# A change to a kernel

A Trainium2 kernel in raw Bass. Each change is traced through the code before it is run; then its result is given, and at the end why.

## The inputs

From the reference program:

~~~python
kernel_name = 'mk_seq_postln_d1_jaxref_r8_74b03e'
~~~

The reference program's inputs, by name, type and shape:

~~~text
L0_attn_x: float32 [8, 1024, 128]
L0_attn_Wq: float32 [128, 128]
L0_attn_bq: float32 [128]
L0_attn_Wk1: float32 [128, 128]
L0_attn_bk1: float32 [128]
L0_attn_Wk2: float32 [128, 128]
L0_attn_bk2: float32 [128]
L0_attn_Wv1: float32 [128, 128]
L0_attn_bv1: float32 [128]
L0_attn_Wv2: float32 [128, 128]
L0_attn_bv2: float32 [128]
L0_attn_g1: float32 [16]
L0_attn_g2: float32 [16]
L0_attn_g3: float32 [16]
L0_attn_g4: float32 [16]
L0_attn_ln_g: float32 [128]
L0_attn_ln_b: float32 [128]
L0_attn_Wo: float32 [128, 128]
L0_attn_bo: float32 [128]
L0_ffn_router_w: float32 [8, 128]
L0_ffn_router_b: float32 [8]
L0_ffn_w1: float32 [8, 128, 512]
L0_ffn_b1: float32 [8, 512]
L0_ffn_w2: float32 [8, 512, 128]
L0_ffn_b2: float32 [8, 128]
L0_ffn_gamma: float32 [128]
L0_ffn_beta: float32 [128]
~~~

## The kernel

This version passes the check below.

~~~python
from contextlib import ExitStack
import concourse.bass as bass
from concourse import mybir
BATCHES, SEQ, C, HEADS, FF = 8, 1024, 128, 16, 512
HEAD = C // HEADS
EPS = 1e-5
TILE = 128
SEQ_TILES = SEQ // TILE
TILES = 4
GROUP = TILES * TILE
SEQ_GROUPS = SEQ // GROUP
GROUPS = BATCHES * SEQ_GROUPS
FCH = FF // 128
XW = C + 2
PERIOD = 4
def build(nc, x, Wq, bq, Wk1, bk1, Wk2, bk2, Wv1, bv1, Wv2, bv2, g1, g2, g3, g4, ln_g, ln_b, Wo, bo,
          w1, b1, w2, b2, gamma, beta, out):
    f32 = mybir.dt.float32
    ALU = mybir.AluOpType
    ACT = mybir.ActivationFunctionType
    x_v = x.rearrange("b (p t) c -> b p t c", t=SEQ_TILES)
    out_v = out.rearrange("b (p t) c -> b p t c", t=SEQ_TILES)
    ctx = ExitStack()
    with ctx:
        def sb(name, shape):
            return ctx.enter_context(nc.sbuf_tensor(name, shape, f32))
        def bank(name):
            return ctx.enter_context(nc.psum_tensor(name, [128, 512], f32))
        def sem(name):
            return ctx.enter_context(nc.semaphore(name))
        ident = sb("ident", [128, 128])
        ones = sb("ones", [128, 128])
        center = sb("center", [128, 128])
        inv_c = sb("inv_c", [128, 1])
        head_mask = sb("head_mask", [128, 128])
        w_raw = sb("w_raw", [128, 6, 128])
        AqT = sb("AqT", [128, XW])
        Ak = sb("Ak", [128, 2, 128])
        Av = sb("Av", [128, 3, 128])
        WoT = sb("WoT", [128, 128])
        Wog = sb("Wog", [128, 128])
        bv_rows = sb("bv_rows", [128, 3, 128])
        nbv_rows = sb("nbv_rows", [128, 2, 128])
        cols = sb("cols", [128, 4])
        gcols = sb("gcols", [128, 4])
        gmask = sb("gmask", [128, 4, 128])
        lnb_wide = sb("lnb_wide", [128, 128])
        bo_rows = sb("bo_rows", [128, 128])
        u_rows = sb("u_rows", [128, 128])
        w1_sb = sb("w1_sb", [128, FF])
        b1_sb = sb("b1_sb", [128, FCH])
        w2_sb = sb("w2_sb", [128, FCH, C])
        b2_rows = sb("b2_rows", [128, C])
        gamma_rows = sb("gamma_rows", [128, C])
        beta_rows = sb("beta_rows", [128, C])
        eps_col = sb("eps_col", [128, 1])
        X = [sb(f"X{i}", [128, SEQ_TILES, XW]) for i in range(2)]
        G_sb = sb("G_sb", [128, XW])
        E_sb = sb("E_sb", [128, 2, 128])
        V_sb = sb("V_sb", [128, 2, 128])
        S_sb = sb("S_sb", [128, 2, 128])
        gv = sb("gv", [128, 2, 128])
        T_sb = sb("T_sb", [128, 2, 128])
        S12 = sb("S12", [128, 128])
        S12g = sb("S12g", [128, 2, 128])
        M_half = sb("M_half", [128, 128])
        M_sb = sb("M_sb", [128, 128])
        PT_sb = sb("PT_sb", [128, XW])
        P_sb = sb("P_sb", [128, XW])
        xT = sb("xT", [128, GROUP])
        zT = sb("zT", [128, GROUP])
        zT_sq = sb("zT_sq", [128, GROUP])
        xu = [sb(f"xu{i}", [128, TILES, C]) for i in range(2)]
        std1 = sb("std1", [128, TILES])
        rstd1 = sb("rstd1", [128, TILES])
        y1 = sb("y1", [128, TILES, C])
        st2 = sb("st2", [128, TILES // 2, 6])
        std2 = sb("std2", [128, TILES])
        rstd2 = sb("rstd2", [128, TILES])
        x1 = sb("x1", [128, TILES, C])
        x1T = sb("x1T", [128, GROUP])
        x1b2 = [sb(f"x1b2{i}", [128, TILES, C]) for i in range(2)]
        x1beta = [sb(f"x1beta{i}", [128, TILES, C]) for i in range(2)]
        hT = sb("hT", [128, FCH, GROUP])
        y2 = sb("y2", [128, TILES, C])
        st3 = sb("st3", [128, TILES // 2, 6])
        std3 = sb("std3", [128, TILES])
        rstd3 = sb("rstd3", [128, TILES])
        y2n = sb("y2n", [128, TILES, C])
        y2g = sb("y2g", [128, TILES, C])
        y3 = sb("y3", [128, TILES, C])
        st4 = sb("st4", [128, TILES // 2, 6])
        std4 = sb("std4", [128, TILES])
        rstd4 = sb("rstd4", [128, TILES])
        res = sb("res", [128, TILES, C])
        xT_ps = bank("xT_ps")
        z_ps = bank("z_ps")
        y_ps = bank("y_ps")
        x1T_ps = bank("x1T_ps")
        up_ps = [bank("up_ps0"), bank("up_ps1")]
        down_ps = bank("down_ps")
        prep_ps = bank("prep_ps")
        var_ps = z_ps[:, 0:TILES]
        w_loaded = sem("w_loaded")
        rows_loaded = sem("rows_loaded")
        x_loaded = [sem("x_loaded0"), sem("x_loaded1")]
        stored = sem("stored")
        const_set = sem("const_set")
        consts = sem("consts")
        w_turned = sem("w_turned")
        w_ready = sem("w_ready")
        u_done = sem("u_done")
        masks_ready = sem("masks_ready")
        gram_done = sem("gram_done")
        ev_done = sem("ev_done")
        s_done = sem("s_done")
        pt_done = sem("pt_done")
        p_done = sem("p_done")
        xT_done = sem("xT_done")
        z_done = sem("z_done")
        y_done = sem("y_done")
        x1T_done = sem("x1T_done")
        up_done = sem("up_done")
        down_done = sem("down_done")
        G_out = sem("G_out")
        PT_out = sem("PT_out")
        P_out = sem("P_out")
        xT_out = sem("xT_out")
        z_out = sem("z_out")
        std1_out = sem("std1_out")
        std2_out = sem("std2_out")
        std3_out = sem("std3_out")
        std4_out = sem("std4_out")
        x1T_out = sem("x1T_out")
        relu_out = sem("relu_out")
        EV_out = sem("EV_out")
        S_out = sem("S_out")
        r1_out = sem("r1_out")
        y1_out = sem("y1_out")
        st2_out = sem("st2_out")
        r2_out = sem("r2_out")
        x1_out = sem("x1_out")
        y2_out = sem("y2_out")
        st3_out = sem("st3_out")
        r3_out = sem("r3_out")
        y2n_out = sem("y2n_out")
        st4_out = sem("st4_out")
        r4_out = sem("r4_out")
        res_out = sem("res_out")
        xu_out = sem("xu_out")
        sq_out = sem("sq_out")
        m_step = sem("m_step")
        M_out = sem("M_out")
        x1b2_out = sem("x1b2_out")
        x1beta_out = sem("x1beta_out")
        y2g_out = sem("y2g_out")
        y3_out = sem("y3_out")
        def wait(eng, s, value):
            if isinstance(value, int) and value <= 0:
                return
            eng.wait_ge(s, value)
        def two(stats, k):
            return stats[:, :, k:6:3]
        def pairs(t, i):
            return t[:, 2 * i:2 * i + 2, :].rearrange("p t c -> p c t")
        def rows(t, n=TILES):
            return t.unsqueeze(1).to_broadcast([128, n, 128])
        class Step:
            def __init__(self, c, i=None):
                self.c, self.i = c, i
                self.s = c % PERIOD
                self.n = c if i is None else i * PERIOD + c
                def has(k):
                    return i is not None or 0 <= c + k < GROUPS
                self.cur, self.prev, self.nxt, self.nxt2 = has(0), has(-1), has(1), has(2)
                self.prep = c % 2 == 0 and has(2)
                self.gram = c % 2 == 1 and has(3)
            def seq(self, k):
                q = (self.c + k) // SEQ_GROUPS
                return q if self.i is None else self.i * (PERIOD // SEQ_GROUPS) + q
            def slot(self, k):
                return ((self.s + k) // SEQ_GROUPS) % 2
            def loads(self, k):
                q = (self.c + k) // PERIOD + 1
                return 16 * q if self.i is None else (self.i + q) * 16
        def run_steps(eng, body):
            first, loops = 1, (GROUPS - 4) // PERIOD
            for c in range(-2, first):
                body(Step(c))
            with eng.Fori(0, loops) as i:
                for c in range(first, first + PERIOD):
                    body(Step(c, i))
            for c in range(first + loops * PERIOD, GROUPS + 1):
                body(Step(c))
        ROWS = 16 * (5 + 3 + 4 + 4 + 3)
        block = ctx.enter_context(nc.Block())
        @block.sync
        def _(sp):
            def load_x(b, slot):
                sp.dma_start(X[slot][:, :, 0:C], x_v[b, :, :, :]).then_inc(x_loaded[slot], 16)
            load_x(0, 0)
            for i, w in enumerate((Wq, Wk1, Wk2, Wv1, Wv2, Wo)):
                sp.dma_start(w_raw[:, i, :], w[:, :]).then_inc(w_loaded, 16)
            load_x(1, 1)
            def pair(b, last):
                for k in range(2):
                    if not last:
                        wait(sp, xu_out, (b + k) * 2 + 2)
                        wait(sp, xT_done, (b + k) * 2 + 2)
                        sp.dma_start(X[k][:, :, 0:C],
                                     x_v[b + (k + 2), :, :, :] if isinstance(b, int) else
                                     x_v[bass.ds(b + (k + 2), 1), :, :, :].rearrange("o p t c -> (o p) t c")
                                     ).then_inc(x_loaded[k], 16)
                    for g in range(SEQ_GROUPS):
                        n = (b + k) * 2 + g
                        wait(sp, res_out, n + 1)
                        o = (out_v[b + k, :, :, :] if isinstance(b, int) else
                             out_v[bass.ds(b + k, 1), :, :, :].rearrange("o p t c -> (o p) t c"))
                        sp.dma_start(o[:, g * TILES:(g + 1) * TILES, :], res[:, :, :]).then_inc(stored, 16)
            with sp.Fori(0, BATCHES // 2 - 1) as i:
                pair(i * 2, False)
            pair(BATCHES - 2, True)
            sp.wait_ge(stored, 16 * GROUPS)
        @block.gpsimd
        def _(pool):
            def columns(dst, v):
                pool.dma_start(dst, v.rearrange("(p o) -> p o", o=1)).then_inc(rows_loaded, 16)
            def spread(dst, v):
                pool.dma_start(dst, v.rearrange("(o c) -> o c", o=1).to_broadcast([128, C])).then_inc(rows_loaded, 16)
            pool.memset(ident[:, :], 0.0).then_inc(const_set, 1)
            pool.memset(head_mask[:, :], 1.0).then_inc(const_set, 1)
            pool.memset(ones[:, :], 1.0)
            pool.memset(center[:, :], -1.0 / C)
            pool.memset(inv_c[:, :], 1.0 / C)
            pool.memset(eps_col[:, :], EPS)
            pool.memset(AqT[:, C + 1:XW], 0.0)
            for i in range(2):
                pool.memset(X[i][:, :, C:C + 1], 1.0)
                pool.memset(X[i][:, :, C + 1:XW], 0.0)
            pool.wait_ge(const_set, 2)
            pool.affine_select(out=ident[:, :], in_=ident[:, :], compare_op=ALU.not_equal, fill=1.0, base=0,
                               pattern=[[-1, 128]], channel_multiplier=1).then_inc(consts, 1)
            columns(cols[:, 0:1], bk1)
            columns(cols[:, 1:2], bk2)
            columns(cols[:, 2:3], ln_g)
            columns(cols[:, 3:4], ln_b)
            columns(AqT[:, C:C + 1], bq)
            for i, v in enumerate((bv1, bv2, bv1)):
                spread(bv_rows[:, i, :], v)
            for i, g in enumerate((g1, g3, g4, g2)):
                pool.dma_start(gcols[:, i:i + 1],
                               g.rearrange("(h o) -> h o", o=1).to_broadcast([HEADS, HEAD])).then_inc(rows_loaded, 16)
            spread(bo_rows[:, :], bo)
            spread(b2_rows[:, :], b2[0, :])
            spread(gamma_rows[:, :], gamma)
            spread(beta_rows[:, :], beta)
            with nc.allow_non_contiguous_dma(reason="b1 by columns, once"):
                pool.dma_start(b1_sb[:, :], b1[0, :].rearrange("(k p) -> p k", p=128)).then_inc(rows_loaded, 16)
            pool.dma_start(w1_sb[:, :], w1[0, :, :]).then_inc(rows_loaded, 16)
            pool.dma_start(w2_sb[:, :, :], w2[0, :, :].rearrange("(k p) c -> p k c", p=128)).then_inc(rows_loaded, 16)
            blocks = head_mask[:, :].rearrange("p (h j) -> p h j", j=HEAD)
            pool.affine_select(out=blocks, in_=blocks, compare_op=ALU.is_ge, fill=0.0, base=0,
                               pattern=[[-HEAD, HEADS], [0, HEAD]], channel_multiplier=1).then_inc(const_set, 1)
            pool.wait_ge(const_set, 3)
            pool.affine_select(out=blocks, in_=blocks, compare_op=ALU.is_ge, fill=0.0, base=HEAD - 1,
                               pattern=[[HEAD, HEADS], [0, HEAD]], channel_multiplier=-1).then_inc(consts, 1)
            pool.wait_ge(consts, 2)
            pool.wait_ge(masks_ready, 1)
            def prepare(b1_):
                wait(pool, S_out, b1_)
                wait(pool, pt_done, b1_ - 1)
                k = (b1_ - 1) * 4
                pool.tensor_tensor(gv[:, :, :], V_sb[:, :, :], gmask[:, 0:2, :], ALU.mult).then_inc(m_step, 1)
                pool.tensor_tensor(S12[:, :], S_sb[:, 0, :], S_sb[:, 1, :], ALU.mult).then_inc(m_step, 1)
                wait(pool, m_step, k + 2)
                pool.tensor_tensor(T_sb[:, :, :], S_sb[:, :, :], gv[:, :, :], ALU.mult).then_inc(m_step, 1)
                pool.tensor_tensor(S12g[:, :, :], rows(S12[:, :], 2), gmask[:, 2:4, :], ALU.mult).then_inc(m_step, 1)
                wait(pool, m_step, k + 4)
                pool.tensor_tensor(M_half[:, :], T_sb[:, 0, :], T_sb[:, 1, :], ALU.add).then_inc(M_out, 1)
                wait(pool, M_out, b1_ * 2 - 1)
                pool.tensor_tensor(M_sb[:, :], M_half[:, :], S12g[:, 0, :], ALU.add).then_inc(M_out, 1)
            def body(st):
                n, s = st.n, st.s
                if st.prev:
                    wait(pool, y2n_out, n)
                    wait(pool, y3_out, n - 1)
                    pool.tensor_tensor(y2g[:, :, :], y2n[:, :, :], rows(gamma_rows[:, :]), ALU.mult).then_inc(y2g_out, 1)
                    wait(pool, y2g_out, n)
                    wait(pool, st4_out, n - 1)
                    wait(pool, x1beta_out, n)
                    pool.tensor_tensor(y3[:, :, :], y2g[:, :, :], x1beta[(s - 1) % 2][:, :, :], ALU.add).then_inc(y3_out, 1)
                if st.nxt:
                    wait(pool, z_out, n + 2)
                    wait(pool, y_done, n + 1)
                    pool.tensor_tensor(zT_sq[:, :], zT[:, :], zT[:, :], ALU.mult).then_inc(sq_out, 1)
                if st.prep:
                    prepare(st.seq(2) + 1)
                if st.nxt2:
                    m = n + 2
                    slot, g = st.slot(2), s % 2
                    wait(pool, x_loaded[slot], st.loads(2))
                    wait(pool, y1_out, m - 1)
                    pool.tensor_tensor(xu[s % 2][:, :, :], X[slot][:, g * TILES:(g + 1) * TILES, 0:C],
                                       rows(u_rows[:, :]), ALU.add).then_inc(xu_out, 1)
                if st.nxt:
                    m = n + 1
                    wait(pool, x1_out, m + 1)
                    wait(pool, y2_out, m - 1)
                    pool.tensor_tensor(x1b2[(s + 1) % 2][:, :, :], x1[:, :, :], rows(b2_rows[:, :]), ALU.add).then_inc(x1b2_out, 1)
                    wait(pool, y3_out, m - 1)
                    pool.tensor_tensor(x1beta[(s + 1) % 2][:, :, :], x1[:, :, :], rows(beta_rows[:, :]), ALU.add).then_inc(x1beta_out, 1)
            run_steps(pool, body)
        @block.scalar
        def _(act):
            def turned(k, dst, src):
                act.wait_ge(w_turned, k)
                act.activation(dst, src, ACT.Copy).then_inc(w_ready, 1)
            turned(1, Ak[:, 0, :], y_ps[:, 0:128])
            turned(2, Ak[:, 1, :], x1T_ps[:, 0:128])
            turned(3, Av[:, 0, :], up_ps[0][:, 0:128])
            turned(4, Av[:, 1, :], up_ps[1][:, 0:128])
            turned(5, WoT[:, :], down_ps[:, 0:128])
            act.wait_ge(consts, 1)
            act.wait_ge(rows_loaded, ROWS)
            act.activation(lnb_wide[:, :], ones[:, :], ACT.Copy, scale=cols[:, 3:4]).then_inc(w_ready, 1)
            act.wait_ge(w_ready, 5)
            act.activation(Wog[:, :], WoT[:, :], ACT.Copy, scale=cols[:, 2:3]).then_inc(w_ready, 1)
            def std(src, dst, done, scale):
                act.activation(dst[:, :], src, ACT.Sqrt, bias=eps_col[:, :], scale=scale).then_inc(done, 1)
            def relu(st, k):
                n = st.n
                wait(act, up_done, n * FCH + (k + 1))
                act.activation(hT[:, k, :], up_ps[k % 2][:, :], ACT.Relu, bias=b1_sb[:, k:k + 1]).then_inc(relu_out, 1)
            def body(st):
                n, s = st.n, st.s
                if st.c == -2:
                    act.wait_ge(gram_done, 1)
                    act.activation(G_sb[:, :], prep_ps[:, 0:XW], ACT.Copy).then_inc(G_out, 1)
                if st.cur:
                    relu(st, 0)
                if st.prev:
                    wait(act, st3_out, n)
                    wait(act, r3_out, n - 1)
                    std(two(st3, 2), std3, std3_out, 1.0 / C)
                if st.cur:
                    relu(st, 1)
                if st.nxt:
                    m = n + 1
                    wait(act, z_done, m + 1)
                    wait(act, y_done, m)
                    wait(act, sq_out, m)
                    act.activation(zT[:, :], z_ps[:, :], ACT.Identity, bias=P_sb[:, C:C + 1]).then_inc(z_out, 1)
                if st.cur:
                    relu(st, 2)
                    relu(st, 3)
                if st.nxt:
                    wait(act, y_done, n + 2)
                    wait(act, r1_out, n + 1)
                    std(var_ps, std1, std1_out, 1.0)
                if st.nxt:
                    wait(act, st2_out, n + 2)
                    wait(act, r2_out, n + 1)
                    std(two(st2, 2), std2, std2_out, 1.0 / C)
                if st.prev:
                    wait(act, st4_out, n)
                    wait(act, r4_out, n - 1)
                    std(two(st4, 2), std4, std4_out, 1.0 / C)
                if st.prep:
                    b = st.seq(2)
                    wait(act, pt_done, b + 1)
                    wait(act, p_done, b)
                    act.activation(PT_sb[:, :], prep_ps[:, 0:XW], ACT.Copy).then_inc(PT_out, 1)
                    wait(act, p_done, b + 1)
                    wait(act, z_done, b * 2)
                    act.activation(P_sb[:, 0:C + 1], prep_ps[:, 0:C + 1], ACT.Copy).then_inc(P_out, 1)
                if st.nxt2:
                    m = n + 2
                    wait(act, xT_done, m + 1)
                    wait(act, z_done, m)
                    act.activation(xT[:, :], xT_ps[:, :], ACT.Copy).then_inc(xT_out, 1)
                if st.nxt:
                    m = n + 1
                    wait(act, x1T_done, m + 1)
                    wait(act, up_done, m * FCH)
                    act.activation(x1T[:, :], x1T_ps[:, :], ACT.Copy).then_inc(x1T_out, 1)
                if st.gram:
                    b = st.seq(3)
                    wait(act, gram_done, b + 1)
                    wait(act, ev_done, b)
                    wait(act, EV_out, b)
                    act.activation(G_sb[:, :], prep_ps[:, 0:XW], ACT.Copy).then_inc(G_out, 1)
            run_steps(act, body)
        @block.vector
        def _(dve):
            dve.wait_ge(consts, 1)
            dve.wait_ge(w_loaded, 16 * 6)
            dve.wait_ge(rows_loaded, ROWS)
            dve.tensor_tensor(AqT[:, 0:C], w_raw[:, 0, :], ident[:, :], ALU.add)
            dve.tensor_tensor(center[:, :], center[:, :], ident[:, :], ALU.add)
            dve.tensor_scalar(nbv_rows[:, :, :], bv_rows[:, 1:3, :], float(SEQ), None, ALU.mult)
            dve.wait_ge(consts, 2)
            for i in range(4):
                dve.tensor_scalar(gmask[:, i, :], head_mask[:, :], gcols[:, i:i + 1], 1.0 / (SEQ * SEQ), ALU.mult, ALU.mult)
            dve.wait_ge(w_ready, 4)
            for i in range(2):
                dve.tensor_tensor(Ak[:, i, :], Ak[:, i, :], ident[:, :], ALU.add)
            dve.tensor_tensor(Av[:, 2, :], Av[:, 0, :], ident[:, :], ALU.add)
            dve.tensor_tensor(Av[:, 1, :], Av[:, 1, :], ident[:, :], ALU.add)
            dve.tensor_tensor(Av[:, 0, :], Av[:, 0, :], ident[:, :], ALU.add)
            dve.wait_ge(u_done, 1)
            dve.tensor_tensor(u_rows[:, :], xT_ps[:, 0:C], bo_rows[:, :], ALU.add).then_inc(masks_ready, 1)
            def stats(t, st, done):
                for i in range(TILES // 2):
                    last = dve.bn_stats(st[:, i, :], pairs(t, i))
                last.then_inc(done, 1)
            def normalize(dst, src, st, rstd, done):
                for t in range(TILES):
                    last = dve.tensor_scalar(dst[:, t, :], src[:, t, :], st[:, t // 2, 3 * (t % 2) + 1:3 * (t % 2) + 2],
                                             rstd[:, t:t + 1], ALU.subtract, ALU.mult)
                last.then_inc(done, 1)
            def body(st):
                n, s = st.n, st.s
                if st.prev:
                    wait(dve, down_done, n)
                    wait(dve, x1b2_out, n)
                    dve.tensor_tensor(y2[:, :, :], down_ps[:, :].rearrange("p (t c) -> p t c", c=C),
                                      x1b2[(s - 1) % 2][:, :, :], ALU.add).then_inc(y2_out, 1)
                    wait(dve, y2_out, n)
                    stats(y2, st3, st3_out)
                if st.prep:
                    b = st.seq(2)
                    wait(dve, ev_done, b + 1)
                    wait(dve, s_done, b)
                    wait(dve, M_out, b * 2)
                    dve.scalar_tensor_tensor(out=E_sb[:, :, :].rearrange("p j c -> p (j c)"),
                                             in0=bv_rows[:, 0:2, :].rearrange("p j c -> p (j c)"),
                                             scalar=G_sb[:, C:C + 1], in1=prep_ps[:, 0:256],
                                             op0=ALU.mult, op1=ALU.add)
                    dve.tensor_tensor(V_sb[:, :, :].rearrange("p j c -> p (j c)"), prep_ps[:, 256:512],
                                      nbv_rows[:, :, :].rearrange("p j c -> p (j c)"), ALU.add).then_inc(EV_out, 1)
                if st.prev:
                    wait(dve, std3_out, n)
                    dve.reciprocal(rstd3[:, :], std3[:, :]).then_inc(r3_out, 1)
                    wait(dve, r3_out, n)
                    wait(dve, y2g_out, n - 1)
                    normalize(y2n, y2, st3, rstd3, y2n_out)
                if st.prep:
                    b = st.seq(2)
                    wait(dve, EV_out, b + 1)
                    wait(dve, s_done, b + 1)
                    for j in range(2):
                        last = dve.scalar_tensor_tensor(out=S_sb[:, j, :], in0=V_sb[:, 1 - j, :],
                                                        scalar=cols[:, j:j + 1],
                                                        in1=prep_ps[:, j * 128:(j + 1) * 128],
                                                        op0=ALU.mult, op1=ALU.add)
                    last.then_inc(S_out, 1)
                if st.nxt:
                    m = n + 1
                    wait(dve, std1_out, m + 1)
                    dve.reciprocal(rstd1[:, :], std1[:, :]).then_inc(r1_out, 1)
                    wait(dve, r1_out, m + 1)
                    wait(dve, y_done, m + 1)
                    wait(dve, xu_out, m + 1)
                    for t in range(TILES):
                        last = dve.scalar_tensor_tensor(out=y1[:, t, :], in0=y_ps[:, t * C:(t + 1) * C],
                                                        scalar=rstd1[:, t:t + 1], in1=xu[(s + 1) % 2][:, t, :],
                                                        op0=ALU.mult, op1=ALU.add)
                    last.then_inc(y1_out, 1)
                    wait(dve, y1_out, m + 1)
                    stats(y1, st2, st2_out)
                if st.prev:
                    wait(dve, y3_out, n)
                    stats(y3, st4, st4_out)
                if st.nxt:
                    m = n + 1
                    wait(dve, std2_out, m + 1)
                    dve.reciprocal(rstd2[:, :], std2[:, :]).then_inc(r2_out, 1)
                    wait(dve, r2_out, m + 1)
                    wait(dve, x1T_done, m)
                    wait(dve, x1beta_out, m)
                    normalize(x1, y1, st2, rstd2, x1_out)
                if st.prev:
                    wait(dve, std4_out, n)
                    dve.reciprocal(rstd4[:, :], std4[:, :]).then_inc(r4_out, 1)
                    wait(dve, r4_out, n)
                    wait(dve, stored, (n - 1) * 16)
                    normalize(res, y3, st4, rstd4, res_out)
            run_steps(dve, body)
        @block.tensor
        def _(pe):
            def mm(o, lhsT, rhs, start=True, stop=True, **kw):
                return pe.matmul(o, lhsT, rhs, start=start, stop=stop, **kw)
            pe.wait_ge(consts, 1)
            pe.wait_ge(w_loaded, 16 * 6)
            for i, dst in ((1, y_ps), (2, x1T_ps), (3, up_ps[0]), (4, up_ps[1]), (5, down_ps)):
                pe.transpose(dst[:, 0:128], w_raw[:, i, :], ident[:, :]).then_inc(w_turned, 1)
            pe.wait_ge(w_ready, 7)
            mm(xT_ps[:, 0:C], lnb_wide[:, :], WoT[:, :]).then_inc(u_done, 1)
            def gram(b1_, m, slot):
                wait(pe, x_loaded[slot], m)
                wait(pe, P_out, b1_ - 1)
                for t in range(SEQ_TILES):
                    last = mm(prep_ps[:, 0:XW], X[slot][:, t, 0:C], X[slot][:, t, :],
                              start=(t == 0), stop=(t == SEQ_TILES - 1))
                last.then_inc(gram_done, 1)
            def up(n, k):
                wait(pe, x1T_out, n + 1)
                wait(pe, relu_out, n * FCH + (k - 1))
                mm(up_ps[k % 2][:, :], w1_sb[:, k * 128:(k + 1) * 128], x1T[:, :]).then_inc(up_done, 1)
            def body(st):
                n, s = st.n, st.s
                if st.c == -2:
                    pe.wait_ge(masks_ready, 1)
                    gram(1, 16, 0)
                if st.cur:
                    up(n, 0)
                    up(n, 1)
                if st.prep:
                    b = st.seq(2)
                    wait(pe, G_out, b + 1)
                    mm(prep_ps[:, 0:256], G_sb[:, 0:C], Av[:, 0:2, :].rearrange("p j c -> p (j c)"))
                    mm(prep_ps[:, 256:512], G_sb[:, C:C + 1].to_broadcast([128, 128]),
                       Av[:, 1:3, :].rearrange("p j c -> p (j c)")).then_inc(ev_done, 1)
                if st.nxt:
                    m = n + 1
                    wait(pe, xT_out, m + 1)
                    wait(pe, P_out, st.seq(1) + 1)
                    wait(pe, std1_out, m)
                    mm(z_ps[:, :], P_sb[:, 0:C], xT[:, :]).then_inc(z_done, 1)
                if st.cur:
                    up(n, 2)
                    up(n, 3)
                if st.prep:
                    b = st.seq(2)
                    wait(pe, EV_out, b + 1)
                    for j in range(2):
                        last = mm(prep_ps[:, j * 128:(j + 1) * 128], Ak[:, j, :], E_sb[:, j, :])
                    last.then_inc(s_done, 1)
                if st.nxt:
                    m = n + 1
                    wait(pe, z_out, m + 1)
                    wait(pe, y1_out, m)
                    for t in range(TILES):
                        mm(y_ps[:, t * C:(t + 1) * C], zT[:, t * TILE:(t + 1) * TILE], Wog[:, :])
                    wait(pe, sq_out, m + 1)
                    for t in range(TILES):
                        last = mm(z_ps[:, t:t + 1], zT_sq[:, t * TILE:(t + 1) * TILE], inv_c[:, :])
                    last.then_inc(y_done, 1)
                if st.cur:
                    wait(pe, relu_out, n * FCH + FCH)
                    wait(pe, y2_out, n)
                    for t in range(TILES):
                        if t == 2 and st.prep:
                            pt(st.seq(2))
                        for k in range(FCH):
                            last = mm(down_ps[:, t * C:(t + 1) * C], hT[:, k, t * TILE:(t + 1) * TILE], w2_sb[:, k, :],
                                      start=(k == 0), stop=(k == FCH - 1))
                    last.then_inc(down_done, 1)
                elif st.prep:
                    pt(st.seq(2))
                if st.prep:
                    b = st.seq(2)
                    wait(pe, PT_out, b + 1)
                    mm(prep_ps[:, 0:C], PT_sb[:, 0:C], center[:, :])
                    mm(prep_ps[:, C:C + 1], center[:, :], PT_sb[:, C:C + 1]).then_inc(p_done, 1)
                if st.nxt2:
                    m = n + 2
                    slot, g = st.slot(2), s % 2
                    wait(pe, x_loaded[slot], st.loads(2))
                    wait(pe, xT_out, m)
                    for t in range(TILES):
                        last = pe.transpose(xT_ps[:, t * TILE:(t + 1) * TILE], X[slot][:, g * TILES + t, 0:C], ident[:, :])
                    last.then_inc(xT_done, 1)
                if st.nxt:
                    m = n + 1
                    wait(pe, x1_out, m + 1)
                    wait(pe, x1T_out, m)
                    for t in range(TILES):
                        last = pe.transpose(x1T_ps[:, t * TILE:(t + 1) * TILE], x1[:, t, :], ident[:, :])
                    last.then_inc(x1T_done, 1)
                if st.gram:
                    b = st.seq(3)
                    slot = st.slot(3)
                    gram(b + 1, st.loads(3), slot)
            def pt(b):
                wait(pe, M_out, (b + 1) * 2)
                mm(prep_ps[:, 0:XW], M_sb[:, :], AqT[:, :], start=True, stop=False)
                mm(prep_ps[:, C:C + 1], S12g[:, 1, :], ones[:, 0:1], start=False, stop=True).then_inc(pt_done, 1)
            run_steps(pe, body)
_ATTN = ['x', 'Wq', 'bq', 'Wk1', 'bk1', 'Wk2', 'bk2', 'Wv1', 'bv1', 'Wv2', 'bv2', 'g1', 'g2', 'g3', 'g4',
         'ln_g', 'ln_b', 'Wo', 'bo']
_FFN = ['w1', 'b1', 'w2', 'b2', 'gamma', 'beta']
_INS = ['L0_attn_' + n for n in _ATTN] + ['L0_ffn_' + n for n in _FFN]
def kernel(**inputs):
    import numpy as _np
    import concourse.bacc as _bacc
    from concourse import mybir as _mybir
    from concourse.bass_utils import run_bass_kernel_spmd as _run
    nc = _bacc.Bacc("TRN2", target_bir_lowering=False, num_devices=1)
    arrays, args = {}, []
    for name in _INS:
        a = _np.ascontiguousarray(inputs[name])
        arrays[f"in_{name}"] = a
        args.append(nc.dram_tensor(f"in_{name}", a.shape, _mybir.dt.from_np(a.dtype), kind="ExternalInput").ap())
    out = nc.dram_tensor("out_0", (BATCHES, SEQ, C), _mybir.dt.float32, kind="ExternalOutput").ap()
    build(nc, *args, out)
    r = _run(nc, [arrays], core_ids=[0])
    return r.results[0]["out_0"]
~~~

## The check

Each version is built for the chip and then run in the instruction-level simulator with its race detector on. The run must end, and the outputs must be finite and agree with the reference within bounds. A version can fail by a data race, a semaphore race, a deadlock, NaN or inf, wrong values, a read of memory that it has not written, or a refusal by the build. The simulator fills memory that was never written with NaN and refuses most reads of bytes that still belong to an earlier tile.

## Change 1, to the kernel above

~~~diff
--- before.py
+++ after.py
@@ -92,7 +92,7 @@
         st4 = sb("st4", [128, TILES // 2, 6])
         std4 = sb("std4", [128, TILES])
         rstd4 = sb("rstd4", [128, TILES])
-        res = sb("res", [128, TILES, C])
+        res = [sb(f"res{i}", [128, TILES, C]) for i in range(2)]
         xT_ps = bank("xT_ps")
         z_ps = bank("z_ps")
         y_ps = bank("y_ps")
@@ -104,7 +104,7 @@
         w_loaded = sem("w_loaded")
         rows_loaded = sem("rows_loaded")
         x_loaded = [sem("x_loaded0"), sem("x_loaded1")]
-        stored = sem("stored")
+        res_free = sem("res_free")
         const_set = sem("const_set")
         consts = sem("consts")
         w_turned = sem("w_turned")
@@ -198,6 +198,7 @@
         def _(sp):
             def load_x(b, slot):
                 sp.dma_start(X[slot][:, :, 0:C], x_v[b, :, :, :]).then_inc(x_loaded[slot], 16)
+            sp.sem_inc(res_free, 32)
             load_x(0, 0)
             for i, w in enumerate((Wq, Wk1, Wk2, Wv1, Wv2, Wo)):
                 sp.dma_start(w_raw[:, i, :], w[:, :]).then_inc(w_loaded, 16)
@@ -216,11 +217,11 @@
                         wait(sp, res_out, n + 1)
                         o = (out_v[b + k, :, :, :] if isinstance(b, int) else
                              out_v[bass.ds(b + k, 1), :, :, :].rearrange("o p t c -> (o p) t c"))
-                        sp.dma_start(o[:, g * TILES:(g + 1) * TILES, :], res[:, :, :]).then_inc(stored, 16)
+                        sp.dma_start(o[:, g * TILES:(g + 1) * TILES, :], res[g][:, :, :]).then_inc(res_free, 16)
             with sp.Fori(0, BATCHES // 2 - 1) as i:
                 pair(i * 2, False)
             pair(BATCHES - 2, True)
-            sp.wait_ge(stored, 16 * GROUPS)
+            sp.wait_ge(res_free, 16 * (GROUPS + 2))
         @block.gpsimd
         def _(pool):
             def columns(dst, v):
@@ -283,10 +284,8 @@
                 n, s = st.n, st.s
                 if st.prev:
                     wait(pool, y2n_out, n)
-                    wait(pool, y3_out, n - 1)
                     pool.tensor_tensor(y2g[:, :, :], y2n[:, :, :], rows(gamma_rows[:, :]), ALU.mult).then_inc(y2g_out, 1)
                     wait(pool, y2g_out, n)
-                    wait(pool, st4_out, n - 1)
                     wait(pool, x1beta_out, n)
                     pool.tensor_tensor(y3[:, :, :], y2g[:, :, :], x1beta[(s - 1) % 2][:, :, :], ALU.add).then_inc(y3_out, 1)
                 if st.nxt:
@@ -340,7 +339,6 @@
                     relu(st, 0)
                 if st.prev:
                     wait(act, st3_out, n)
-                    wait(act, r3_out, n - 1)
                     std(two(st3, 2), std3, std3_out, 1.0 / C)
                 if st.cur:
                     relu(st, 1)
@@ -363,7 +361,6 @@
                     std(two(st2, 2), std2, std2_out, 1.0 / C)
                 if st.prev:
                     wait(act, st4_out, n)
-                    wait(act, r4_out, n - 1)
                     std(two(st4, 2), std4, std4_out, 1.0 / C)
                 if st.prep:
                     b = st.seq(2)
@@ -442,7 +439,6 @@
                     wait(dve, std3_out, n)
                     dve.reciprocal(rstd3[:, :], std3[:, :]).then_inc(r3_out, 1)
                     wait(dve, r3_out, n)
-                    wait(dve, y2g_out, n - 1)
                     normalize(y2n, y2, st3, rstd3, y2n_out)
                 if st.prep:
                     b = st.seq(2)
@@ -483,8 +479,8 @@
                     wait(dve, std4_out, n)
                     dve.reciprocal(rstd4[:, :], std4[:, :]).then_inc(r4_out, 1)
                     wait(dve, r4_out, n)
-                    wait(dve, stored, (n - 1) * 16)
-                    normalize(res, y3, st4, rstd4, res_out)
+                    wait(dve, res_free, n * 16)
+                    normalize(res[(s - 1) % 2], y3, st4, rstd4, res_out)
             run_steps(dve, body)
         @block.tensor
         def _(pe):
~~~

### Trace

**Step 1. Hunks in order.**
- `res` becomes a list of two `[128, TILES, C]` fp32 SBUF tensors, `res0` and `res1`.
- Semaphore `stored` is replaced by `res_free`.
- The SP block gains `sp.sem_inc(res_free, 32)` before its first DMA.
- The store reads `res[g]` and increments `res_free` by 16.
- SP's last wait becomes `res_free >= 16 * (GROUPS + 2)`.
- Pool loses `wait(pool, y3_out, n - 1)` before the `y2g` write and `wait(pool, st4_out, n - 1)` before the `y3` write.
- ACT loses `r3_out, n - 1` before `std3` and `r4_out, n - 1` before `std4`.
- DVE loses `y2g_out, n - 1` before the `y2n` write.
- DVE's guard on the result buffer becomes `wait(dve, res_free, n * 16)`, and it writes `res[(s - 1) % 2]`.

**Step 2. Space and names.** One more `res` costs 4 × 128 × 4 = 2048 bytes per partition, which is small growth. The semaphore count is unchanged. No printed line still names `stored` or uses `res` as one tensor.

**Step 3. Do writer and reader pick the same buffer?** At step n the DVE normalizes group n − 1.
- n = 1 (c = 1, s = 1): the write goes to `res[0]`. SP's group 0 has k = 0, g = 0 and reads `res[0]`.
- n = 2: `res[1]`, and group 1 has g = 1.
- n = 4 (c = 4, s = 0): (−1) % 2 = 1. Group 3 has g = 1.
- n = 16: s = 0, `res[1]`, and group 15 has g = 1.

Since PERIOD is 4, the parity of s equals that of n inside the loop too. `wait(sp, res_out, n + 1)` orders each store after its normalize. The indices agree.

**Step 4. Pool's removed `y3_out, n - 1`.** Could Pool overwrite `y2g` at step n while its own `y3` add of step n − 1 still reads it? Pool first waits for `y2n_out >= n`. The DVE reaches that normalize only after step n − 1, where it executed `wait(dve, y3_out, n)` with its own n one lower, so `y3_out >= n - 1`. The previous add has therefore completed on all cores. At n = 2, `y2n_out` = 2 implies `y3_out` = 1. This link is implied.

**Step 5. Pool's removed `st4_out, n - 1`.** `y3` is read at step n − 1 by `stats(y3, ...)` and later by `normalize(res...)`, both on the DVE. Both precede the `y2n` normalize of step n in DVE's strict FIFO. Between them, at step n, stand `y2_out`, `st3_out` through `std3_out`, and `r3_out`. The increment of `y2n_out` is attached to a later DVE instruction, and Pool waits for it before writing `y3`. The removed wait never covered the second reader anyway; the `y2n_out` path covers both.

**Step 6. ACT's removed waits.** `std3` at step n overwrites what `dve.reciprocal(rstd3...)` read at step n − 1. ACT waits for `st3_out >= n`. The DVE issues those stats after step n − 1, in which it executed `wait(dve, r3_out, n)` with its lower n. So `r3_out >= n - 1` is implied. For `std4`, ACT waits for `st4_out >= n`, and the DVE had passed `wait(dve, r4_out, ...)` for n − 1 before it. Both links are kept.

**Step 7. DVE's removed `y2g_out, n - 1`.** `y2n` is overwritten at step n, and Pool read it for `y2g` at step n − 1. Pool executed `wait(pool, y2g_out, ...)` before the `y3` add, and the DVE waited for that `y3_out` at step n − 1. So the Pool read is complete. Together with steps 4 to 6, every removed wait is implied by others.

**Step 8. Seed of `res_free`.** `sp.sem_inc(res_free, 32)` stands on SP before every store. At n = 1 the DVE needs 16 and at n = 2 it needs 32; the seed alone meets both, and both buffers are free then. The Trainium skill's DMA rules say to dedicate a semaphore to DMA and that it must be 0 at its first DMA use. Here it stands at 32. Whether the build or the simulator checks this is not shown by the printed lines. The final value is 32 + 16 × 16 = 288, and the final wait is 16 × 18 = 288, so the count is exact and no hang follows.

**Step 9. What meets the wait at n = 3?** The DVE needs `res_free >= 48` before it overwrites `res[0]`, which store 0 reads. The intended reading is seed 32 plus all 16 of store 0. Can store 1 contribute? SP's lines are: wait `res_out` 1, issue store 0, wait `res_out` 2, issue store 1. SP has no wait on `res_free` between them. `res_out` reaches 2 once the DVE finishes step n = 2, whose guard was 32, met by the seed. So store 0 may still be in flight when store 1 is issued.

Both stores post sixteen separate increments to the same semaphore. The value 48 can be reached as 32 + 12 from store 0 + 4 from store 1. The Trainium skill's page "DMA: Bandwidth & Descriptors" names exactly this case: two DMAs in flight sharing one semaphore let a threshold pass before the earlier one has landed, because the later one's early engine completions fill the count. Being issued on one queue does not make all of store 0's increments land before store 1's.

**Step 10. Does another path order store 0 before store 1 or before that wait?** The store's completion signals only `res_free`. The X loads between pairs on SP wait for `xu_out` and `xT_done`, which do not depend on stores. No PE, ACT or Pool line waits on `res_free`. The DVE's n = 2 wait of 32 gives no information about store 0. Nothing orders them.

**Step 11. The old form and later trips.** Before, the DVE waited for `(n - 1) * 16` before the single `res` was written. Store j had fully completed before `res_out` could release store j + 1, so one store was in flight. Now, at a middle trip n = 9, the threshold is 144 = 32 + 7 × 16, meant as stores 0 to 6. Store 7 is already releasable through `res_out` = 8, since the n = 8 guard of 128 asks only for six stores' worth. The same ambiguity holds at n = 16: threshold 256 means stores 0 to 13, with store 14 possibly in flight. SP's final wait asks for the full total and is unambiguous.

**Step 12. Weighing.** The removed waits are all implied, the buffer parity agrees, and the totals agree. The fault is `wait(dve, res_free, n * 16)` from n = 3 on: increments of two unordered stores on one semaphore can meet it. Its consequence, the DVE overwriting `res[0]` under store 0's read, is a data race on the same edge, but the semaphore is where it arises and should be reported first. In time the stores probably finish a full step earlier, so values would likely come out right; a detector that judges ordering should still object. The nonzero seed is a smaller risk of another refusal. The forecast is a semaphore race on `res_free`.

Verdict before the run: it fails with a semaphore race (chance of passing: 8 in 100).

### Result

The version failed with a semaphore race.

~~~text
SemaphoreRace: DVE (I-993) waits for semaphore $104 res_free >= 48, which can be met by SP (I-88) (incremented it to 48) and also by SP (I-94) (incremented it to 64): on hardware the wait may pass after either.
~~~

## Trying a fix

Step 9 found this fault. DVE (I-993) is the n = 3 wait for 48 before `res[0]` is rewritten; SP (I-88) matches store 0, which brings 32 to 48, and SP (I-94) store 1, which brings 48 to 64. Each buffer needs its own semaphore, so that only its own stores count.

~~~diff
--- before.py
+++ after.py
@@ -105,5 +105,5 @@
         rows_loaded = sem("rows_loaded")
         x_loaded = [sem("x_loaded0"), sem("x_loaded1")]
-        res_free = sem("res_free")
+        res_free = [sem("res_free0"), sem("res_free1")]
         const_set = sem("const_set")
         consts = sem("consts")
@@ -199,5 +199,6 @@
             def load_x(b, slot):
                 sp.dma_start(X[slot][:, :, 0:C], x_v[b, :, :, :]).then_inc(x_loaded[slot], 16)
-            sp.sem_inc(res_free, 32)
+            for g in range(2):
+                sp.sem_inc(res_free[g], 16)
             load_x(0, 0)
             for i, w in enumerate((Wq, Wk1, Wk2, Wv1, Wv2, Wo)):
@@ -218,9 +219,10 @@
                         o = (out_v[b + k, :, :, :] if isinstance(b, int) else
                              out_v[bass.ds(b + k, 1), :, :, :].rearrange("o p t c -> (o p) t c"))
-                        sp.dma_start(o[:, g * TILES:(g + 1) * TILES, :], res[g][:, :, :]).then_inc(res_free, 16)
+                        sp.dma_start(o[:, g * TILES:(g + 1) * TILES, :], res[g][:, :, :]).then_inc(res_free[g], 16)
             with sp.Fori(0, BATCHES // 2 - 1) as i:
                 pair(i * 2, False)
             pair(BATCHES - 2, True)
-            sp.wait_ge(res_free, 16 * (GROUPS + 2))
+            for g in range(2):
+                sp.wait_ge(res_free[g], 16 * (GROUPS // 2 + 1))
         @block.gpsimd
         def _(pool):
@@ -480,5 +482,7 @@
                     dve.reciprocal(rstd4[:, :], std4[:, :]).then_inc(r4_out, 1)
                     wait(dve, r4_out, n)
-                    wait(dve, res_free, n * 16)
+                    q = (st.c + 1) // 2
+                    free = q if st.i is None else st.i * (PERIOD // 2) + q
+                    wait(dve, res_free[(s - 1) % 2], free * 16)
                     normalize(res[(s - 1) % 2], y3, st4, rstd4, res_out)
             run_steps(dve, body)
~~~

At n = 3 the wait on `res_free0` is for 32, the seed plus store 0; store 2 needs `res_out` 3, which follows that wait. At n = 16 `res_free1` needs 128, the seed plus seven stores. Each ends at 144, as the last waits ask. New risks are one more semaphore, the loop's count expression and a fault among the removed waits that the first stop hid; their traced orderings hold, so a pass is likely. Chance of passing: 91 in 100.

The patched version passed the check.

The run confirms the split: the patched version ends, agrees with the reference and shows no race, though it was not run on a chip. The patch cures the fault, since each buffer's wait now counts only the seed and that buffer's stores. It gives up neither the double buffering nor the overlap of two stores, at the price of one more semaphore. No run tested the seeds or any removed wait alone.

## Why change 1 failed

The deciding rule is on the DMA page of the Trainium skill: engines post their increments separately, so with two DMAs in flight on one semaphore a wait for less than their total can pass before the earlier one has landed. Before the change, the guard of `(n - 1) * 16` on `stored` kept one store in flight.

A chip could be harmed: the page reports this arithmetic passing early on trn2, and here the DVE could overwrite `res[0]` during store 0's read. This kernel's corruption was not run.

The trace in hindsight. The forecast was right. Steps 9 and 11 decided it, and their counts hold (144 means seven stores, 256 means fourteen).

Step 10 has a false clause: `xu_out` and `xT_done`, "which do not depend on stores". The `xu_out` wait of 10 needs `y1_out` 8 through Pool, made by the DVE at n = 6, after its n = 5 guard of 80. The chain reaches only older stores and cannot order store 0 before the n = 3 wait, so the finding stands.

The nonzero seed doubted in step 8 remains in the patched version as 16 per semaphore. The check accepts it; the page's rule of 0 at first DMA use leaves it unsettled for a chip.

To carry over. When a result buffer is doubled and its DMA stores keep one shared semaphore, count how many stores can be in flight at each intermediate wait. If a later store that the threshold does not count can add to the count before the wait passes, and nothing orders that addition after the earlier store's own increments, the threshold does not prove the earlier one finished, even when seeds and totals agree.
